# A change to a kernel

A Trainium2 kernel in raw Bass. Each change is traced through the code before it is run; then its result is given, and at the end why.

## The inputs

From the reference program:

~~~python
kernel_name = 'mk_seq_postln_d2_jaxref_r8_15b184'
~~~

The reference program's inputs, by name, type and shape:

~~~text
L0_attn_x: float32 [4, 1024, 128]
L0_attn_Wqkv: float32 [384, 128]
L0_attn_Wout: float32 [128, 128]
L0_ffn_Wg: float32 [8, 128]
L0_ffn_W1: float32 [8, 256, 128]
L0_ffn_W2: float32 [8, 256, 128]
L0_ffn_W3: float32 [8, 128, 256]
L1_attn_w_qkv: float32 [384, 128]
L1_attn_w_out: float32 [128, 128]
L1_attn_b_out: float32 [128]
L1_ffn_rW1: float32 [128, 256]
L1_ffn_rb1: float32 [256]
L1_ffn_rW2: float32 [256, 4]
L1_ffn_rb2: float32 [4]
L1_ffn_We1: float32 [4, 128, 512]
L1_ffn_be1: float32 [4, 512]
L1_ffn_We2: float32 [4, 512, 128]
L1_ffn_be2: float32 [4, 128]
~~~

## The kernel

This version passes the check below. Parts that the changes do not touch are left out, as marked.

~~~python
from contextlib import ExitStack
import numpy as np
import concourse.bass as bass
from concourse import mybir
ALU = mybir.AluOpType
ACT = mybir.ActivationFunctionType
AXX = mybir.AxisListType.X
F32 = mybir.dt.float32
F32R = mybir.dt.float32r
U32 = mybir.dt.uint32
P = 128
B, T, D, H = 4, 1024, 128, 16
DK = D // H
NTOK = B * T
CH = 512
TPC = CH // P
CPB = T // CH
KT = T // P
NT = NTOK // P
HG = 4
G = H // HG
NG = B * G
SLOT = 32
E0, F0 = 8, 256
E1, F1 = 4, 512
NH = E0 * F0 // P
assert NH == E1 * F1 // P
# ... lines 28 to 33 left out
PAIRS = KT * HG
# ... lines 35 to 38 left out
def steps_of(causal):
    out = []
    for qc in range(CPB):
        for kt in range(KT if not causal else (qc + 1) * TPC):
            q0 = max(qc * CH, kt * P) if causal else qc * CH
            out.append([qc, kt, q0, (qc + 1) * CH - q0, False])
        out[-1][4] = True
    return out
class Causal:
    def __init__(self, sem):
        self.n = 0
        self.steps = steps_of(True)
        self.S = len(self.steps)
# ... lines 52 to 54 left out
        self.loads = 4 * HG
        self.stacks_loaded = [sem(f"l0_stacks_loaded{p}") for p in range(2)]
        self.zeroed = sem("l0_zeroed")
# ... lines 58 to 78 left out
class Full:
# ... lines 80 to 82 left out
    def __init__(self, sem):
        self.n = 1
        self.steps = steps_of(False)
        self.S = len(self.steps)
        assert self.S % NP == 0 and self.S * PAIRS_STEP == PAIRS
        self.last = [s for s, x in enumerate(self.steps) if x[4]]
        self.E = HG * self.S
        self.gap = HG * (self.last[0] + 1)
        self.zeroed = sem("l1_zeroed")
        self.loads = 1 + HG
# ... lines 93 to 96 left out
        self.negmax_ready = [sem(f"l1_negmax_ready{h}") for h in range(CPB)]
        self.aug_kept = [sem(f"l1_aug_kept{h}") for h in range(CPB)]
        self.aug_loaded = [[sem(f"l1_aug_loaded{p}{h}") for h in range(CPB)] for p in range(2)]
# ... lines 100 to 122 left out
class Chain:
# ... lines 124 to 127 left out
    def link(self, ins, apart=None):
# ... lines 129 to 131 left out
        if apart is not None:
            self.eng.sem_inc(apart, 1)
def build_program(nc, d, out):
    with ExitStack() as ctx:
# ... lines 136 to 139 left out
        bank = [ctx.enter_context(nc.psum_tensor(f"bank{i}", [P, CH], F32)) for i in range(4)]
        score = [ctx.enter_context(nc.psum_tensor(f"score{i}", [P, 2, CH], F32)) for i in range(NS)]
# ... lines 142 to 146 left out
        expert_row = sb("expert_row", [2 * E0, E0, P], F32R)
        iota8 = sb("iota8", [P, E0])
        w_qkv0 = sb("w_qkv0", [P, 3, P])
        w_qkv1 = sb("w_qkv1", [P, 5, P])
        w_o = [sb(f"w_o{n}", [P, D]) for n in range(2)]
        b_o1 = sb("b_o1", [P, D])
        wg = sb("wg", [P, E0])
        w3 = sb("w3", [P, NH, P])
        rw1 = sb("rw1", [P, F0])
        rb1 = sb("rb1", [P, 2])
        rw2 = sb("rw2", [P, 2, E1])
        rb2 = sb("rb2", [P, E1])
        be1 = sb("be1", [P, NH])
        be2 = sb("be2", [2 * E0, D])
        x_tm = sb("x_tm", [P, NT, D])
        v_all = sb("v_all", [P, NT, D])
        o_tm = sb("o_tm", [P, NT, D])
        st6 = sb("st6", [P, 2, TPC, 6])
        mv = sb("mv", [P, 2, TPC, 2])
        rstd = sb("rstd", [P, 2, TPC])
        mhalf = sb("mhalf", [P, TPC])
        sc8 = sb("sc8", [P, TPC, 8])
        mx8 = sb("mx8", [P, TPC, 8])
        ix8 = sb("ix8", [P, TPC, 8], U32)
        ixf = sb("ixf", [P, TPC, 8])
        lead = sb("lead", [P, TPC])
        e_sm = sb("e_sm", [P, TPC, E1])
        p12 = sb("p12", [P, 2, TPC])
        gts = sb("gts", [P, 2, TPC, 8])
        g_halves = sb("g_halves", [P, TPC, 2 * E0])
        with ExitStack() as overlay:
            def osb(name, shape, dt=F32):
# ... lines 179 to 184 stand in the diff
            o_rcp = osb("o_rcp", [P, TPC, HG])
# ... lines 186 to 197 stand in the diff
            ot = osb("ot", [P, CH])
            gate_bc = [osb(f"gate_bc{i}", [P, CH]) for i in range(2)]
            act_s = [osb(f"act_s{i}", [P, CH]) for i in range(2)]
            lin_u = [osb(f"lin_u{i}", [P, CH]) for i in range(2)]
# ... lines 202 to 214 stand in the diff
                rot = [layer_only.enter_context(nc.sbuf_tensor(f"rot{i}", [P, CH], F32)) for i in range(4)]
            with ExitStack() as layer_only:
                rh = layer_only.enter_context(nc.sbuf_tensor("rh", [P, 2, CH], F32))
                we2 = layer_only.enter_context(nc.sbuf_tensor("we2", [P, NH, P], F32))
        q_scr0 = nc.dram_tensor("q_scr0", [B, 2, P, T], F32, kind="Internal").ap()
        k_scr0 = nc.dram_tensor("k_scr0", [B, 2, P, T], F32, kind="Internal").ap()
        q_scr1 = nc.dram_tensor("q_scr1", [B, H, SLOT, T], F32, kind="Internal").ap()
        k_scr1 = nc.dram_tensor("k_scr1", [B, H, 3 * DK + 2, T], F32, kind="Internal").ap()
        aug_scr = nc.dram_tensor("aug_scr", [2, CPB, P, SLOT], F32, kind="Internal").ap()
        const_loaded = sem("const_loaded")
        w_loaded = sem("w_loaded")
        raw_loaded = [sem(f"raw_loaded{k}") for k in range(2)]
        we2_loaded = sem("we2_loaded")
        rope_loaded = sem("rope_loaded")
        rows_ready = sem("rows_ready")
        w_upper = sem("w_upper")
        w_lower = sem("w_lower")
        fills = sem("fills")
        apart = sem("apart")
        FILLS = 1
        apart_pool = sem("apart_pool")
        first_loaded = sem("first_loaded")
        pads_set = sem("pads_set")
        pads_stored = sem("pads_stored")
        layers = [Causal(sem), Full(sem)]
        class Stage:
            def __init__(self, n):
                self.x_turned = sem(f"st{n}_x_turned")
                self.xt_ready = sem(f"st{n}_xt_ready")
                self.qkv_ready = sem(f"st{n}_qkv_ready")
                self.halves_hi = sem(f"st{n}_halves_hi")
                self.halves_lo = sem(f"st{n}_halves_lo")
                self.v_saved = sem(f"st{n}_v_saved")
                self.stored = sem(f"st{n}_stored")
                self.done = sem(f"st{n}_done")
                if n == 0:
                    self.x_in = [sem(f"st0_x_in{p}") for p in range(2)]
                    self.pair_stored = [sem(f"st0_pair_stored{p}") for p in range(2)]
# ... lines 253 to 263 left out
                self.gate_t = sem(f"st{n}_gate_t")
# ... lines 265 to 294 left out
        stages = [Stage(n) for n in range(3)]
# ... lines 296 to 302 left out
        x_tiles = d["x"].rearrange("(t p) c -> p t c", p=P)
# ... lines 304 to 312 left out
        def pe_scores(pe, L, i, p, s):
# ... lines 314 to 316 left out
            for hp in range(HG // 2):
# ... lines 318 to 322 left out
        def pe_values(pe, L, i, p, s):
# ... lines 324 to 327 left out
            if kt == 0:
                pe.wait_ge(L.o_free, CPB * i + qc + 1)
            for j in range(HG):
                last = nc.tensor.matmul(bank[qc][SLOT * j:SLOT * (j + 1), q0 - qc * CH:q0 - qc * CH + w],
# ... lines 332 to 334 left out
        def pe_round(pe, L, i, p, prev, nxt):
            for s in range(L.S):
# ... lines 337 to 340 left out
                if prev and s == L.norm_prev:
                    pe_norm(pe, L, CPB * i - 1, L.job_norm_prev(i))
                if s == L.norm_0:
                    pe_norm(pe, L, CPB * i, L.job_norm_0(i))
        def pe_causal(pe, L):
# ... lines 346 to 348 left out
            with pe.Fori(0, NG // 2 - 1) as u:
# ... lines 350 to 352 left out
            pe_norm(pe, L, CPB * NG - 1, 2 * NG - 1)
        def act_exp(act, L, i, s):
            w = L.steps[s][3]
            act.wait_ge(L.pv_done, i * L.S + s + 1)
            for hp in range(HG // 2):
# ... lines 358 to 365 left out
        def act_causal(act, L):
# ... lines 367 to 369 left out
            with act.Fori(0, NG // 2 - 1) as u:
# ... lines 371 to 374 left out
        def dve_clip(dve, L, i, s):
            qc, kt, q0, w, _ = L.steps[s]
            for hp in range(HG // 2):
# ... lines 378 to 386 left out
        def dve_divide(turned, tile, g):
            c = dve_chain[0]
            t4 = turned.rearrange("p (t j c) -> p t j c", t=TPC, j=HG)
            dst = o_tm[:, bass.ds(tile, TPC), bass.ds(g * HG * DK, HG * DK)].rearrange("p t (j c) -> p t j c", c=DK)
            c.link(nc.vector.reciprocal(o_rcp[:, :, :], t4[:, :, :, DK]))
            c.link(nc.vector.tensor_tensor(dst, t4[:, :, :, 0:DK],
                                           o_rcp[:, :, :, None].broadcast_to([P, TPC, HG, DK]), ALU.mult))
        def dve_norm(dve, L, job, tile, g):
            dve.wait_ge(L.spare_ready, job + 1)
            dve_divide(bank[3][:, :], tile, g)
            dve.sem_inc(L.spare_free, 1)
            dve.sem_inc(L.normed, 1)
        def causal_links(L, prev, nxt):
            return 2 * (1 + prev) + sum(2 * (L.steps[s][2] == L.steps[s][1] * P)
                                        for s in range(0 if nxt else AHEAD, L.S))
        def dve_round(dve, L, i, prev, nxt):
            b, g = bg(i)
            for s, (qc, kt, q0, w, last_step) in enumerate(L.steps):
                if last_step:
                    dve.wait_ge(L.pv_done, NP + i * L.S + s + 1)
                    nc.vector.tensor_copy(o_sb[:, :], bank[qc][:, :]).then_inc(L.o_saved, 1)
                    dve.wait_ge(L.o_saved, CPB * i + qc + 1)
                    dve.sem_inc(L.o_free, 1)
                ahead = L.around(i, s + AHEAD, prev, nxt)
                if ahead:
                    dve_clip(dve, L, *ahead)
                if prev and s == L.norm_prev:
                    pb, pg = bg(i - 1)
                    dve_norm(dve, L, L.job_norm_prev(i), pb * KT + TPC, pg)
                if s == L.norm_0:
                    dve_norm(dve, L, L.job_norm_0(i), b * KT, g)
        def dve_fill_values(dve, L):
            for p in range(2):
                nc.vector.memset(v_st[p][:, :, :, :], 0.0).then_inc(fills, 1)
            dve.wait_ge(fills, FILLS + 4 * L.n + 2)
            for p in range(2):
# ... lines 423 to 429 stand in the diff
            total = c.n
            per = causal_links(L, True, True)
            with dve.Fori(0, NG // 2 - 1) as u:
                for k in range(2):
                    c.at(total + (2 * u + k) * per)
                    dve_round(dve, L, 2 * u + 1 + k, True, True)
                    assert c.n == per
            total += (NG - 2) * per
            c.at(total)
            dve_round(dve, L, NG - 1, True, False)
            dve_norm(dve, L, 2 * NG - 1, (B - 1) * KT + TPC, G - 1)
        def pool_stage_v(pool, L, i, p):
# ... lines 442 to 451 stand in the diff
                    pool_stage_v(pool, L, 2 * u + p + 2, p)
        def pool_causal(pool, L):
# ... lines 454 to 465 stand in the diff
                r = SLOT * j
                for t in range(2):
                    rt = slice(r + 2 * DK * t, r + 2 * DK * (t + 1))
                    sp.dma_start(k_st[p][rt, j, :].bitcast(F32), halves(k_scr0, 0, 2)).then_inc(L.stacks_loaded[p], 16)
                    sp.dma_start(q_st[p][rt, :].bitcast(F32),
                                 halves(q_scr0, t, 1).broadcast_to([2, DK, T])).then_inc(L.stacks_loaded[p], 16)
        def sp_store_pads(sp):
            sp.wait_ge(pads_set, 1)
            for c in range(3 * DK, SLOT):
                sp.dma_start(q_scr1[:, :, c, :].rearrange("b h n -> (b h) n"),
                             pad_rows[:, :]).then_inc(pads_stored, 16)
            sp.wait_ge(pads_set, 2)
            for c in range(3 * DK, 3 * DK + 2):
# ... lines 479 to 487 stand in the diff
            sp.dma_start(x_tm[:, :, :], x_tiles).then_inc(w_loaded, 16)
            sp.dma_start(b_o1[:, :], d["b_o1"].broadcast_to([P, D])).then_inc(w_loaded, 16)
            sp.dma_start(rb2[:, :], d["rb2"].broadcast_to([P, E1])).then_inc(w_loaded, 16)
            with sp.Fori(0, NG // 2 - 1) as u:
                for k in range(2):
                    i = 2 * u + 2 + k
                    sp.wait_ge(L.scores_ready, 2 * (i - 1) * L.S)
                    sp_load_causal(sp, L, i, k)
            sp.wait_ge(pads_stored, 16 * (DK + 2))
        def rows_of(j):
            r = ROWS * (j * SLOT // ROWS)
            return r, slice(r, r + ROWS)
        def pe_half_pair(pe, L, i, p, m, half, pos, slot):
            if half == 0 and (not isinstance(pos, int) or pos > 1):
                pe.wait_ge(L.ring_free, pos - 1)
            qt, j = m // HG, PAIR_HEADS[m % HG]
            r, rows = rows_of(j)
            ins = nc.tensor.matmul(ring[slot][:, half, :], q_st[p][rows, qt * P:(qt + 1) * P],
                                   k_st[p][rows, j, half * CH:(half + 1) * CH], start=True, stop=True,
                                   tile_position=(r, 0))
            if half == 1:
                ins.then_inc(L.ring_ready, 1)
        def pe_full_norm(pe, L, chunk, pos, slot):
            pe.wait_ge(L.o_saved, chunk + 1)
            pe.wait_ge(L.ring_free, pos - 1)
            for t in range(TPC):
                last = nc.tensor.transpose(ring[slot][:, 0, t * P:(t + 1) * P], o_sb[:, t * P:(t + 1) * P],
                                           ident[:, :])
            last.then_inc(L.ring_ready, 1)
        def pe_score(pe, L, i, p, e):
            s, j = e // HG, e % HG
# ... lines 519 to 527 left out
        def pe_full_values(pe, L, i, p, s):
            qc, kt, q0, w, last_step = L.steps[s]
            pe.wait_ge(L.exp_done, L.E * i + HG * (s + 1))
            if s == 0:
                pe.wait_ge(L.v_staged, i + 1)
            if kt == 0 and (qc > 0 or not isinstance(i, int) or i > 0):
                pe.wait_ge(L.o_saved, CPB * i + qc)
            for j in range(HG):
# ... lines 536 to 539 left out
        def pe_full_round(pe, L, i, p, prev, nxt):
            k = 0
            base = L.ring_base(i)
            for s in range(L.S):
# ... lines 544 to 546 left out
                for j in range(HG):
                    if ahead:
                        pe_score(pe, L, ahead[0], ahead[1], HG * ahead[2] + j)
# ... lines 550 to 556 left out
                if prev and s == L.NORM_PREV:
                    pe_full_norm(pe, L, CPB * i - 1, base + k, L.ring_slot(i, k))
                    k += 1
                if s == L.NORM_0:
                    pe_full_norm(pe, L, CPB * i, base + k, L.ring_slot(i, k))
                    k += 1
            return base + k, L.ring_slot(i, k)
        def pe_full(pe, L):
            pe.wait_ge(L.stacks_loaded[0], 16 * L.loads)
            for m in range(L.FIRST):
                for half in range(CPB):
                    pe_half_pair(pe, L, 0, 0, m, half, m, m % 2)
            for e in range(HG * AHEAD):
                pe_score(pe, L, 0, 0, e)
            pe_full_round(pe, L, 0, 0, False, True)
            with pe.Fori(0, NG // 2 - 1) as u:
# ... lines 573 to 575 left out
            pe_full_norm(pe, L, CPB * NG - 1, pos, slot)
        def act_full_exp(act, L, i, s):
            act.wait_ge(L.pv_done, i * L.S + s + 1)
            for j in range(HG):
                e = HG * s + j
# ... lines 581 to 601 left out
        def act_full(act, L):
# ... lines 603 to 605 left out
            with act.Fori(0, NG // 2 - 1) as u:
# ... lines 607 to 609 left out
        def dve_pair(dve, L, m, pos, slot):
            qt, j = m // HG, PAIR_HEADS[m % HG]
# ... lines 612 to 626 left out
        def dve_full_norm(dve, L, tile, g, pos, slot):
            dve.wait_ge(L.ring_ready, pos + 1)
            dve_divide(ring[slot][:, 0, :], tile, g)
            dve.sem_inc(L.ring_free, 1)
            dve.sem_inc(L.normed, 1)
        def dve_full_round(dve, L, i, prev, nxt):
# ... lines 633 to 635 left out
            for s in range(L.S):
                for up, m in L.pairs_at(s, nxt):
                    dve_pair(dve, L, m, base + k, L.ring_slot(i, k))
                    if (m + 1) % (PAIRS // CPB) == 0:
                        dve_negmax(dve, L, i + up, (m + 1) // (PAIRS // CPB) - 1, base + k)
                    k += 1
                if prev and s == L.NORM_PREV:
                    pb, pg = bg(i - 1)
                    dve_full_norm(dve, L, pb * KT + TPC, pg, base + k, L.ring_slot(i, k))
                    k += 1
                if s == L.NORM_0:
                    dve_full_norm(dve, L, b * KT, g, base + k, L.ring_slot(i, k))
                    k += 1
            return base + k, L.ring_slot(i, k)
        def full_links(prev, nxt):
            return 2 * (1 + nxt) + 2 * (1 + prev)
        def dve_full(dve, L):
            c = dve_chain[0] = Chain(dve, L.chain)
            dve_fill_values(dve, L)
            for m in range(L.FIRST):
                dve_pair(dve, L, m, m, m % 2)
                if m == PAIRS // CPB - 1:
                    dve_negmax(dve, L, 0, 0, m)
            dve_full_round(dve, L, 0, False, True)
            total = c.n
            per = full_links(True, True)
            with dve.Fori(0, NG // 2 - 1) as u:
                for k in range(2):
                    c.at(total + (2 * u + k) * per)
                    dve_full_round(dve, L, 2 * u + 1 + k, True, True)
                    assert c.n == per
            c.at(total + (NG - 2) * per)
            pos, slot = dve_full_round(dve, L, NG - 1, True, False)
            dve_full_norm(dve, L, (B - 1) * KT + TPC, G - 1, pos, slot)
# ... lines 670 to 676 stand in the diff
                r = SLOT * j
                sp.dma_start(k_st[p][r:r + 3 * DK + 2, j, :].bitcast(F32),
                             k_scr1[bass.ds(b, 1), bass.ds(g * HG + j, 1), :, :].rearrange("b h c n -> (b h) c n")
                             ).then_inc(L.stacks_loaded[p], 16)
            sp.dma_start(q_st[p][:, :].bitcast(F32),
                         q_scr1[bass.ds(b, 1), bass.ds(g * HG, HG), :, :].rearrange("b h c n -> (b h) c n")
                         ).then_inc(L.stacks_loaded[p], 16)
        def sp_load_aug(sp, L, i, p, half):
            sp.wait_ge(L.negmax_ready[half], i + 1)
            sp.dma_start(aug_scr[p, half, :, :], negmax_t[:, half, :]).then_inc(L.aug_kept[half], 16)
            sp.wait_ge(L.aug_kept[half], 16 * (i + 1))
            kept = aug_scr[p, half, :, :].rearrange("(x h j t) n -> h j t x n", x=P // SLOT, h=2, j=HG)
            for k in range(2):
                r = 3 * DK + k
                sp.dma_start(q_st[p][r:r + SLOT * (HG - 1) + 1:SLOT, half * CH:(half + 1) * CH].bitcast(F32),
                             kept[k]).then_inc(L.aug_loaded[p][half], 16)
        def sp_full(sp, L):
            for p in range(2):
                sp.wait_ge(L.zeroed, p + 1)
                sp_load_full(sp, L, p, p)
            sp_load_aug(sp, L, 0, 0, 0)
            sp_load_aug(sp, L, 0, 0, 1)
            sp_load_aug(sp, L, 1, 1, 0)
            with sp.Fori(0, NG // 2 - 1) as u:
                for k in range(2):
                    i = 2 * u + 2 + k
                    sp.wait_ge(L.scores_ready, L.E * (i - 1))
                    sp_load_full(sp, L, i, k)
                    sp_load_aug(sp, L, i - 1, 1 - k, 1)
                    sp_load_aug(sp, L, i, k, 0)
            sp_load_aug(sp, L, NG - 1, 1, 1)
# ... lines 708 to 718 left out
        def sp_store_halves(sp, st, c, b, hh):
            sp.wait_ge(st.halves_lo, 2 * (c + 1))
            sp.wait_ge(st.halves_hi, 2 * (c + 1))
            for a, scr, order in ((0, q_scr1, "hhl"), (1, k_scr1, "hlh")):
                for t, what in enumerate(order):
                    src = qk_hi[a] if what == "h" else qk_lo[a]
                    dst = scr[bass.ds(b, 1), :, DK * t:DK * (t + 1), hh * CH:(hh + 1) * CH].rearrange(
# ... lines 726 to 728 left out
        def sp_store_pair(sp, st, c, b, hh):
            sp.wait_ge(st.halves_lo, 2 * (c + 1))
            sp.wait_ge(st.halves_hi, 2 * (c + 1))
            for a, scr in ((0, q_scr0), (1, k_scr0)):
                for t, half in enumerate((qk_hi, qk_lo)):
                    dst = scr[bass.ds(b, 1), t, :, hh * CH:(hh + 1) * CH].rearrange("b c n -> (b c) n")
                    sp.dma_start(dst, half[2 * hh + a][:, :]).then_inc(st.pair_stored[hh], 16)
        PAIR = 4 * 16
# ... lines 737 to 743 left out
        SPC = NH
        n_exp = [E0, E1]
# ... lines 746 to 751 left out
        def pe_hidden(pe, st, c, par, n, layer):
# ... lines 753 to 757 left out
            for k in range(2 if layer == 0 else 1):
                for a, (w, x) in enumerate(((w_hi[k], x_hi[par]), (w_lo[k], x_hi[par]), (w_hi[k], x_lo[par]))):
# ... lines 760 to 762 left out
        def pe_gate_rows(pe, st, c, e, layer):
            if e == 0:
                pe.wait_ge(st.gate_t, c + 1)
            pe.wait_ge(st.gbc_saved, c * n_exp[layer] + e + 1)
            nc.tensor.matmul(bank[1][:, :], expert_row[:, e, :], gate_t[:, :], start=True,
                             stop=True).then_inc(st.gbc_ready, 1)
        def pe_beside(pe, st, n, back, front, par, layer):
            pl = plan[layer]
            if back is not None:
# ... lines 772 to 779 left out
                for k, at in enumerate((pl.q, pl.k)):
                    if n == at:
# ... lines 782 to 784 left out
                        for a in range(2):
                            last = nc.tensor.matmul(bank[2 + a][:, :], w_qkv1[:, 2 * k + a, :], xt2[:, :],
                                                    start=True, stop=True)
                        last.then_inc(st.qk_ready, 1)
                if n == pl.v:
                    pe.wait_ge(st.rot_done, 2 * back + 2)
                    for t in range(TPC):
                        last = nc.tensor.matmul(bank[2][:, slice_of(t)], xt2[:, slice_of(t)], w_qkv1[:, 4, :],
                                                start=True, stop=True)
                    last.then_inc(st.v_ready, 1)
            if front is not None:
# ... lines 796 to 798 left out
                if n == pl.o_proj:
                    pe.wait_ge(st.ot_ready, front + 1)
                    if layer == 0 and back is not None:
                        pe.wait_ge(st.v_saved, back + 1)
# ... lines 803 to 806 left out
                if n == pl.x_turn:
                    pe.wait_ge(st.norm, front + 1)
                    pe_turn_tiles(bank[3], xs[par]).then_inc(st.x_turned, 1)
                if n == pl.hidden:
                    pe.wait_ge(st.xt_ready, front + 1)
                    pe.wait_ge(st.x_upper, front + 1)
                    for f in range(2):
                        last = nc.tensor.matmul(bank[2 + f][:, :], rw1[:, slice_of(f)], xt[0][:, :], start=True,
                                                stop=True)
                    last.then_inc(st.router_h, 1)
                if n == pl.router:
                    if layer == 0:
                        pe.wait_ge(st.xt_ready, front + 1)
                        for t in range(TPC):
                            last = nc.tensor.matmul(bank[2][:, t * 8:t * 8 + 8], xt[0][:, slice_of(t)], wg[:, :],
# ... lines 822 to 829 left out
                if n == pl.g_turn:
                    pe.wait_ge(st.gates, front + 1)
                    for t in range(TPC):
                        last = nc.tensor.transpose(bank[3][0:2 * E0, slice_of(t)], g_halves[:, t, :], ident[:, :])
# ... lines 834 to 836 left out
        def pe_chunk(pe, st, c, par, back, front, layer):
            per = SPC // n_exp[layer]
            w = w3 if layer == 0 else we2
            for n in range(SPC):
# ... lines 841 to 849 left out
                if n == 0:
                    pe.wait_ge(st.y_saved, c + 1)
                    if layer == 1:
                        nc.tensor.matmul(bank[0][:, :], be2[:, :], gate_t[:, :].bitcast(F32), start=True, stop=False)
# ... lines 854 to 856 left out
        def pe_end(pe, st, layer):
            pe.wait_ge(rows_ready, 1)
# ... lines 859 to 866 left out
            with pe.Fori(0, B - 1) as u:
                pe_chunk(pe, st, 2 * u + 1, 1, 2 * u, 2 * u + 2, layer)
                pe_chunk(pe, st, 2 * u + 2, 0, 2 * u + 1, 2 * u + 3, layer)
            pe_chunk(pe, st, 2 * B - 1, 1, 2 * B - 2, None, layer)
            for n in range(SPC):
                pe_beside(pe, st, n, 2 * B - 1, None, 0, layer)
        def act_beside(act, st, n, back, front, par, layer):
            pl = plan[layer]
            if back is not None:
                if n == pl.x2_turn:
                    act.wait_ge(st.xt2_turned, back + 1)
                    nc.scalar.activation(xt2[:, :], bank[2][:, :], ACT.Copy).then_inc(st.xt2_ready, 1)
                if layer == 0 and n in (pl.k, pl.v):
                    a = 0 if n == pl.k else 1
                    act.wait_ge(st.rot_sum, 2 * back + a + 1)
                    act.wait_ge(st.done, back + 1)
                    nc.scalar.activation(qk_hi[a][:, :].bitcast(F32R), rot[2 * a][:, :],
                                         ACT.Copy).then_inc(st.halves_hi, 1)
            if front is not None:
# ... lines 886 to 888 left out
                if n == pl.x_turn:
                    act.wait_ge(st.x_turned, front + 1)
                    nc.scalar.activation(xt[0][:, :], bank[3][:, :], ACT.Copy).then_inc(st.xt_ready, 1)
# ... lines 892 to 903 left out
                if n == pl.g_turn:
                    act.wait_ge(st.gates_turned, front + 1)
                    nc.scalar.activation(gate_t[:, :], bank[3][0:2 * E0, :], ACT.Copy).then_inc(st.gate_t, 1)
# ... lines 907 to 928 left out
        def act_end(act, st, layer):
            for n in range(SPC):
                act_beside(act, st, n, None, 0, 0, layer)
                if n == plan[layer].o_turn:
                    for k in range(2 if layer == 0 else 1):
                        act.wait_ge(raw_loaded[k], 16 * (layer + 1) if k == 0 else 16)
                        nc.scalar.activation(w_hi[k][:, :], w_raw[k][:, :], ACT.Copy).then_inc(w_upper, 1)
            act_chunk(act, st, 0, 0, None, 1, layer)
            with act.Fori(0, B - 1) as u:
                act_chunk(act, st, 2 * u + 1, 1, 2 * u, 2 * u + 2, layer)
                act_chunk(act, st, 2 * u + 2, 0, 2 * u + 1, 2 * u + 3, layer)
            act_chunk(act, st, 2 * B - 1, 1, 2 * B - 2, None, layer)
            for n in range(SPC):
                act_beside(act, st, n, 2 * B - 1, None, 0, layer)
# ... lines 943 to 989 left out
        def dve_spread(ch, st):
            ch.link(nc.vector.tensor_tensor(
                gts[:, :, :, :], iota8[:, None, None, :].broadcast_to([P, 2, TPC, E0]),
                ixf[:, :, 0:2].rearrange("p t k -> p k t")[:, :, :, None].broadcast_to([P, 2, TPC, E0]),
                ALU.is_equal))
            ch.link(nc.vector.tensor_tensor(gts[:, :, :, :], gts[:, :, :, :],
                                            p12[:, :, :, None].broadcast_to([P, 2, TPC, E0]), ALU.mult))
            ch.link(nc.vector.tensor_tensor(gts[:, 0, :, :], gts[:, 0, :, :], gts[:, 1, :, :], ALU.add))
            ch.link(nc.vector.tensor_copy(g_halves[:, :, 0:E0].bitcast(F32R), gts[:, 0, :, :]))
            nc.vector.tensor_tensor(g_halves[:, :, E0:2 * E0].bitcast(F32R), gts[:, 0, :, :], g_halves[:, :, 0:E0],
                                    ALU.subtract).then_inc(st.gates, 1)
        def dve_beside(dve, st, n, back, front, par, layer):
            pl = plan[layer]
            fc, bc = dve_front[0], dve_back[0]
            if back is not None:
                if n == pl.y_turn:
                    bc.at(back * BACK_LINKS)
                    dve.wait_ge(st.y_turned, back + 1)
                    bc.link(nc.vector.tensor_tensor(res[1][:, :, :], xs[par][:, :, :],
                                                    bank[3][:, :].rearrange("p (t c) -> p t c", c=D), ALU.add))
                    dve_stats(bc, res[1], 1, st.stats2)
                    assert bc.n == BACK_LINKS
                if n == pl.norm2:
                    dve.wait_ge(st.rstd2, back + 1)
                    if layer == 1:
                        dve.wait_ge(st.done, back + 1)
                    dve.sem_inc(apart, 1)
                    dve_normalise(res[1], x_out, 1).then_inc(st.norm2, 1)
                    if layer == 0:
                        dve.wait_ge(st.norm2, back + 1)
                        dve.sem_inc(apart, 1)
                        nc.vector.tensor_copy(x_tm[:, bass.ds(back * TPC, TPC), :],
                                              x_out[:, :, :]).then_inc(st.x_kept, 1)
                for a, at in enumerate((pl.q, pl.k)):
                    if n == at:
                        dve.wait_ge(st.qk_ready, 2 * back + a + 1)
                        half = slice(par * CH, (par + 1) * CH)
# ... lines 1027 to 1029 left out
                if n == pl.v:
                    dve.wait_ge(st.v_ready, back + 1)
                    dve.sem_inc(apart, 1)
                    nc.vector.tensor_copy(v_all[:, bass.ds(back * TPC, TPC), :],
                                          bank[2][:, :].rearrange("p (t c) -> p t c", c=D)).then_inc(st.v_saved, 1)
# ... lines 1035 to 1038 left out
            if front is not None:
                if n == pl.o_turn - 1:
                    nc.vector.tensor_copy(os_[:, :, :], o_tm[:, bass.ds(front * TPC, TPC), :]).then_inc(st.o_in, 1)
                if n == pl.o_proj:
                    fc.at(front * FRONT_LINKS[layer] + layer)
                    dve.wait_ge(st.o_proj, front + 1)
                    dve.sem_inc(apart, 1)
                    fc.link(nc.vector.tensor_tensor(res[0][:, :, :], x_tm[:, bass.ds(front * TPC, TPC), :],
                                                    bank[2][:, :].rearrange("p (t c) -> p t c", c=D), ALU.add))
                    if layer == 1:
                        fc.link(nc.vector.tensor_tensor(res[0][:, :, :], res[0][:, :, :],
                                                        b_o1[:, None, :].broadcast_to([P, TPC, D]), ALU.add))
                    dve_stats(fc, res[0], 0, st.stats)
                if n == pl.norm:
                    dve.wait_ge(st.rstd, front + 1)
                    dve_normalise(res[0], xs[par], 0).then_inc(st.norm, 1)
                if n == pl.x_turn:
                    dve.wait_ge(st.x_upper, front + 1)
                    nc.vector.tensor_tensor(x_lo[par][:, :], xt[0][:, :], x_hi[par][:, :].bitcast(F32),
# ... lines 1058 to 1088 left out
        def dve_end(dve, st, layer):
# ... lines 1090 to 1092 left out
            for n in range(SPC):
                dve_beside(dve, st, n, None, 0, 0, layer)
                if n == plan[layer].norm:
                    for k in range(2 if layer == 0 else 1):
                        dve.wait_ge(w_upper, 2 * layer + k + 1)
                        nc.vector.tensor_tensor(w_lo[k][:, :], w_raw[k][:, :], w_hi[k][:, :].bitcast(F32),
# ... lines 1099 to 1102 left out
            with dve.Fori(0, B - 1) as u:
                dve_chunk(dve, st, 2 * u + 1, 1, 2 * u, 2 * u + 2, layer)
                dve_chunk(dve, st, 2 * u + 2, 0, 2 * u + 1, 2 * u + 3, layer)
            dve_chunk(dve, st, 2 * B - 1, 1, 2 * B - 2, None, layer)
            for n in range(SPC):
                dve_beside(dve, st, n, 2 * B - 1, None, 1, layer)
        def pool_rstd(pool, pc, wait, sig, k, val):
            pool.wait_ge(wait, val)
            pool.sem_inc(apart_pool, 1)
            pc.link(nc.gpsimd.tensor_scalar(rstd[:, k, :], mv[:, k, :, 1], EPS, None, ALU.add))
            nc.gpsimd.tensor_tensor(rstd[:, k, :], rstd[:, k, :], mhalf[:, :], ALU.pow).then_inc(sig, 1)
        def pool_back(pool, pc, st, c, layer):
            pool_rstd(pool, pc, st.stats2, st.rstd2, 1, c + 1)
            if layer == 0:
                for a in range(2):
                    pool.wait_ge(st.rot_done, 2 * c + a + 1)
                    nc.gpsimd.tensor_tensor(rot[2 * a][:, :], rot[2 * a][:, :], rot[2 * a + 1][:, :],
                                            ALU.add).then_inc(st.rot_sum, 1)
        def pool_end(pool, st, layer):
            pc = Chain(pool, st.pool_chain)
            for c in range(2):
                pool_rstd(pool, pc, st.stats, st.rstd, 0, c + 1)
            with pool.Fori(0, 2 * B - 2) as c:
                pc.at(2 + 2 * c)
                pool_back(pool, pc, st, c, layer)
                pool_rstd(pool, pc, st.stats, st.rstd, 0, c + 3)
            for c in (2 * B - 2, 2 * B - 1):
                pc.at(2 + 2 * (2 * B - 2) + c - (2 * B - 2))
                pool_back(pool, pc, st, c, layer)
        @block.sync
        def _(sp):
            def load_x(c):
                sp.dma_start(xs[c % 2][:, :, :], x_tiles[:, bass.ds(c * TPC, TPC), :]).then_inc(st.x_in[c % 2], 16)
            st = stages[0]
            for t, name in FIRST:
                sp.dma_start(t[tuple(slice(None) for _ in t.shape)], d[name]).then_inc(first_loaded, 16)
            load_x(0)
# ... lines 1140 to 1157 stand in the diff
                sp.dma_start(w_raw[k][:, :], d[name]).then_inc(raw_loaded[k], 16)
            sp.dma_start(rope_a[:, :], d["rope_a"]).then_inc(rope_loaded, 16)
            sp.dma_start(rope_b[:, :], d["rope_b"]).then_inc(rope_loaded, 16)
            st = stages[1]
            with sp.Fori(0, B) as b:
                for hh in range(2):
                    c = 2 * b + hh
                    sp_store_halves(sp, st, c, b, hh)
                    sp.wait_ge(st.stored, STORES * (c + 1))
                    sp.wait_ge(st.v_saved, c + 1)
                    sp.wait_ge(st.x_kept, c + 1)
                    sp.sem_inc(st.done, 1)
            sp_full(sp, layers[1])
            sp.wait_ge(layers[1].normed, CPB * NG)
            sp.dma_start(w_raw[0][:, :], d["we1"]).then_inc(raw_loaded[0], 16)
            sp.dma_start(we2[:, :, :], d["we2"]).then_inc(we2_loaded, 16)
            st = stages[2]
            with sp.Fori(0, 2 * B) as c:
                sp.wait_ge(st.norm2, c + 1)
                sp.dma_start(out_tiles[:, bass.ds(c * TPC, TPC), :], x_out[:, :, :]).then_inc(st.stored, 16)
                sp.wait_ge(st.stored, 16 * (c + 1))
                sp.sem_inc(st.done, 1)
# ... lines 1180 to 1188 stand in the diff
            pool_full(pool, layers[1])
            pool_end(pool, stages[2], 1)
        @block.scalar
        def _(act):
            st = stages[0]
            with act.Fori(0, B) as u:
                for par in range(2):
                    c = 2 * u + par
                    act.wait_ge(st.x_turned, c + 1)
                    nc.scalar.activation(xt[par][:, :], bank[3 - par][:, :], ACT.Copy).then_inc(st.xt_ready, 1)
                    act.wait_ge(st.qkv_ready, c + 1)
                    act.wait_ge(st.pair_stored[par], PAIR * (u + 1))
                    for a in range(2):
                        nc.scalar.activation(qk_hi[2 * par + a][:, :].bitcast(F32R), hbank[2 * par + a],
# ... lines 1203 to 1210 stand in the diff
            act.wait_ge(stages[1].done, 2 * B + 1)
            act_full(act, layers[1])
            act_end(act, stages[2], 1)
        @block.vector
        def _(dve):
            dve.sem_inc(layers[0].exp_done, NS)
            dve.sem_inc(layers[0].o_free, 2)
            dve.sem_inc(layers[0].spare_free, 1)
            for L in layers:
                dve.sem_inc(L.pv_done, NP)
            for layer, st in enumerate(stages[1:]):
                dve.sem_inc(st.s_done, h_banks[layer])
                dve.sem_inc(st.gbc_saved, 1)
                dve.sem_inc(st.y_saved, 1)
                dve.sem_inc(st.done, 1)
            dve.sem_inc(stages[1].u_done, NS)
# ... lines 1227 to 1233 stand in the diff
                    c = 2 * u + par
                    dve.wait_ge(st.qkv_ready, c + 1)
                    for a in range(2):
                        dve.wait_ge(st.halves_hi, 2 * c + a + 1)
                        nc.vector.tensor_tensor(qk_lo[2 * par + a][:, :].bitcast(F32R), hbank[2 * par + a],
                                                qk_hi[2 * par + a][:, :], ALU.subtract).then_inc(st.halves_lo, 1)
# ... lines 1240 to 1247 stand in the diff
            dve_end(dve, stages[1], 0)
            dve.wait_ge(stages[1].done, 2 * B + 1)
            dve_full(dve, layers[1])
            dve.wait_ge(layers[1].normed, CPB * NG)
            dve_end(dve, stages[2], 1)
        @block.tensor
        def _(pe):
            pe.wait_ge(first_loaded, 16 * len(FIRST))
            st = stages[0]
            with pe.Fori(0, B) as u:
                for par in range(2):
                    c = 2 * u + par
                    pe.wait_ge(st.x_in[par], 16 * (u + 1))
                    pe_turn_tiles(bank[3 - par], xs[par]).then_inc(st.x_turned, 1)
                    pe.wait_ge(st.xt_ready, c + 1)
                    pe.wait_ge(st.v_saved, c + 1)
                    pe_qkv(st, w_qkv0, xt[par], par)
            pe.wait_ge(st.v_saved, 2 * B + 2)
            pe.wait_ge(const_loaded, ALL_CONSTS)
            pe_causal(pe, layers[0])
            pe.wait_ge(w_loaded, ALL_W)
            pe_end(pe, stages[1], 0)
            pe.wait_ge(stages[1].done, 2 * B + 1)
            pe_full(pe, layers[1])
            pe_end(pe, stages[2], 1)
_IN_NAMES = ["x", "ident", "tri", "expert_row", "iota8", "w_qkv0", "w_qkv1", "w_o0", "w_o1", "rope_a",
             "rope_b", "b_o1", "wg", "w1", "w2", "w3", "rw1", "rb1", "rw2", "rb2", "we1", "be1", "we2", "be2"]
def _layout(i):
    f = np.float32
    a = {k: np.asarray(v) for k, v in i.items()}
    c = np.ascontiguousarray
    o = {"x": a["L0_attn_x"].reshape(NTOK, D), "ident": np.eye(P, dtype=f)}
    o["tri"] = np.triu(np.ones((P, P), f))
    er = np.zeros((2 * E0, E0, P), f)
    for e in range(E0):
        er[e, e] = er[E0 + e, e] = 1
    o["expert_row"] = er
    o["iota8"] = np.tile(np.arange(E0, dtype=f), (P, 1))
    w = a["L0_attn_Wqkv"].reshape(3, P, D)
    o["w_qkv0"] = c(w.transpose(2, 0, 1))
    w = a["L1_attn_w_qkv"].reshape(3, H, DK // 2, 2, D)
    rows = [np.concatenate([w[s, :, :, t], w[s, :, :, t]], axis=1).reshape(P, D) for s in range(2) for t in range(2)]
# ... lines 1290 to 1292 left out
    ang = np.outer(np.arange(T, dtype=f), inv).astype(f)
    cos, sin = np.cos(ang).astype(f).T, np.sin(ang).astype(f).T
    o["rope_a"] = c(np.tile(np.concatenate([cos, sin]), (H, 1)))
    o["rope_b"] = c(np.tile(np.concatenate([-sin, cos]), (H, 1)))
    o["w_o0"] = c(a["L0_attn_Wout"].T)
    o["w_o1"] = c(a["L1_attn_w_out"].T)
    o["b_o1"] = a["L1_attn_b_out"].reshape(1, D)
    o["wg"] = c(a["L0_ffn_Wg"].T)
    o["w1"] = c(a["L0_ffn_W1"].transpose(2, 0, 1)).reshape(P, NH * P)
    o["w2"] = c(a["L0_ffn_W2"].transpose(2, 0, 1)).reshape(P, NH * P)
    o["w3"] = c(a["L0_ffn_W3"].transpose(2, 0, 1).reshape(F0 // P, P, E0, D).transpose(1, 2, 0, 3).reshape(P, NH, D))
    o["rw1"] = a["L1_ffn_rW1"]
    o["rb1"] = c(a["L1_ffn_rb1"].reshape(2, P).T)
    o["rw2"] = c(a["L1_ffn_rW2"].reshape(2, P, E1).transpose(1, 0, 2))
    o["rb2"] = a["L1_ffn_rb2"].reshape(1, E1)
    o["we1"] = c(a["L1_ffn_We1"].transpose(1, 0, 2)).reshape(P, NH * P)
    o["be1"] = c(a["L1_ffn_be1"].reshape(NH, P).T)
    o["we2"] = c(a["L1_ffn_We2"].reshape(NH, P, D).transpose(1, 0, 2))
    o["be2"] = np.zeros((2 * E0, D), f)
    o["be2"][0:E1] = o["be2"][E0:E0 + E1] = a["L1_ffn_be2"]
    return {k: c(o[k]) for k in _IN_NAMES}
def kernel(**inputs):
# ... lines 1315 to 1319 left out
    out = nc.dram_tensor("out_dram", (NTOK, D), F32, kind="ExternalOutput").ap()
    build_program(nc, aps, out)
    r = _run(nc, [arrays], core_ids=[0])
    return np.asarray(r.results[0]["out_dram"]).reshape(B, T, D)
~~~

## The check

Each version is built for the chip and then run in the instruction-level simulator with its race detector on. The run must end, and the outputs must be finite and agree with the reference within bounds. A version can fail by a data race, a semaphore race, a deadlock, NaN or inf, wrong values, a read of memory that it has not written, or a refusal by the build. The simulator fills memory that was never written with NaN and refuses most reads of bytes that still belong to an earlier tile. The race detector takes semaphore waits and drains, with what follows from them, as order. Queue order serves between TensorE's matmuls and transposes, except in the row-tile case below; on another engine it does not order a compute instruction's write after an earlier compute instruction's read, whatever the distance. It also counts as data races, when nothing orders them, two engines on one PSUM bank and 32-partition quadrant, reads included; two matmuls from different row tiles of one tiling mode into one bank and quadrant; and two Pool instructions in which different Q7 cores both read or both write the same 16 partitions, the cores being counted from each operand's start partition. A wait on an engine's compute instruction covers its earlier compute instructions. Most reads of SBUF or PSUM bytes last written under another tensor's name are refused, padding included.

## Change 1, to the kernel above

~~~diff
--- before.py
+++ after.py
@@ -179,6 +179,7 @@
                 return overlay.enter_context(nc.sbuf_tensor(name, shape, dt))
             k_st = [osb(f"k_st{p}", [P, HG, T], F32R) for p in range(2)]
             q_st = [osb(f"q_st{p}", [P, T], F32R) for p in range(2)]
+            pad_rows = osb("pad_rows", [HG * H, T])
             v_st = [osb(f"v_st{p}", [P, KT, HG, SLOT]) for p in range(2)]
             probs = [osb(f"probs{p}", [P, HG, CH]) for p in range(NP)]
             o_sb = osb("o_sb", [P, CH])
@@ -186,12 +187,11 @@
             negmax = osb("negmax", [P, CPB, HG, TPC])
             negmax2 = osb("negmax2", [P, CPB, 2, HG * TPC])
             negmax_t = osb("negmax_t", [P, CPB, SLOT])
-            pad_rows = osb("pad_rows", [HG * H, T])
         with ExitStack() as overlay:
-            xs = [osb(f"xs{i}", [P, TPC, D]) for i in range(2)]
+            w_raw = [osb(f"w_raw{k}", [P, NH * P]) for k in range(2)]
+            w_hi = [osb(f"w_hi{k}", [P, NH * P], F32R) for k in range(2)]
+            w_lo = [osb(f"w_lo{k}", [P, NH * P], F32R) for k in range(2)]
             x_out = osb("x_out", [P, TPC, D])
-            xt = [osb(f"xt{i}", [P, CH]) for i in range(2)]
-            xt2 = xt[1]
             x_hi = [osb(f"x_hi{i}", [P, CH], F32R) for i in range(2)]
             x_lo = [osb(f"x_lo{i}", [P, CH], F32R) for i in range(2)]
             os_ = osb("os_", [P, TPC, D])
@@ -202,13 +202,13 @@
             hid = [osb(f"hid{i}", [P, CH]) for i in range(2)]
             y_sb = osb("y_sb", [P, CH])
             res = [osb(f"res{i}", [P, TPC, D]) for i in range(2)]
+            gate_t = osb("gate_t", [2 * E0, CH], F32R)
+            xs = [osb(f"xs{i}", [P, TPC, D]) for i in range(2)]
+            xt = [osb(f"xt{i}", [P, CH]) for i in range(2)]
+            xt2 = xt[1]
             qk_hi = [osb(f"qk_hi{i}", [P, CH]) for i in range(4)]
             qk_lo = [osb(f"qk_lo{i}", [P, CH]) for i in range(4)]
             expert_raw = osb("expert_raw", [2 * E0, E0, P])
-            gate_t = osb("gate_t", [2 * E0, CH], F32R)
-            w_raw = [osb(f"w_raw{k}", [P, NH * P]) for k in range(2)]
-            w_hi = [osb(f"w_hi{k}", [P, NH * P], F32R) for k in range(2)]
-            w_lo = [osb(f"w_lo{k}", [P, NH * P], F32R) for k in range(2)]
             with ExitStack() as layer_only:
                 rope_a = layer_only.enter_context(nc.sbuf_tensor("rope_a", [P, T], F32))
                 rope_b = layer_only.enter_context(nc.sbuf_tensor("rope_b", [P, T], F32))
@@ -423,7 +423,6 @@
                 nc.vector.memset(v_st[p][:, :, :, DK:DK + 1], 1.0).then_inc(fills, 1)
         def dve_causal(dve, L):
             c = dve_chain[0] = Chain(dve, L.chain)
-            dve_fill_values(dve, L)
             for s in range(AHEAD):
                 dve_clip(dve, L, 0, s)
             dve_round(dve, L, 0, False, True)
@@ -442,10 +441,11 @@
             b, g = bg(i)
             src = v_all[:, bass.ds(b * KT, KT), bass.ds(g * HG * DK, HG * DK)].rearrange("p t (j c) -> p t j c", c=DK)
             nc.gpsimd.tensor_copy(v_st[p][:, :, :, 0:DK], src).then_inc(L.v_staged, 1)
-        def pool_values(pool, L):
+        def pool_first_values(pool, L):
             pool.wait_ge(fills, FILLS + 4 * (L.n + 1))
             for p in range(2):
                 pool_stage_v(pool, L, p, p)
+        def pool_next_values(pool, L):
             with pool.Fori(0, NG // 2 - 1) as u:
                 for p in range(2):
                     pool.wait_ge(L.pv_done, NP + (2 * u + p + 1) * L.S)
@@ -454,12 +454,15 @@
             for p in range(2):
                 nc.gpsimd.memset(k_st[p][:, :, :].bitcast(F32), 0.0).then_inc(L.zeroed, 1)
             nc.gpsimd.memset(pad_rows[:, :], 0.0).then_inc(pads_set, 1)
+            pool.wait_ge(stages[0].v_saved, 2 + CPB)
+            pool_first_values(pool, L)
+            pool.wait_ge(stages[0].v_saved, 2 * B + 2)
             pool.wait_ge(pads_stored, 16 * DK)
             nc.gpsimd.memset(pad_rows[:, :], 1.0).then_inc(pads_set, 1)
-            pool_values(pool, L)
-        def sp_load_causal(sp, L, i, p):
+            pool_next_values(pool, L)
+        def sp_load_causal(sp, L, i, p, heads=range(HG)):
             b, g = bg(i)
-            for j in range(HG):
+            for j in heads:
                 def halves(scr, first, n):
                     return scr[bass.ds(b, 1), first:first + n, bass.ds(g * HG * DK + j * DK, DK), :].rearrange(
                         "b t c n -> (b t) c n")
@@ -479,9 +482,6 @@
                 sp.dma_start(k_scr1[:, :, c, :].rearrange("b h n -> (b h) n"),
                              pad_rows[:, :]).then_inc(pads_stored, 16)
         def sp_causal(sp, L):
-            for p in range(2):
-                sp.wait_ge(L.zeroed, p + 1)
-                sp_load_causal(sp, L, p, p)
             sp_store_pads(sp)
             for t, name in WEIGHTS:
                 sp.dma_start(t[tuple(slice(None) for _ in t.shape)], d[name]).then_inc(w_loaded, 16)
@@ -670,7 +670,8 @@
         def pool_full(pool, L):
             for p in range(2):
                 nc.gpsimd.memset(k_st[p][:, :, :].bitcast(F32), 0.0).then_inc(L.zeroed, 1)
-            pool_values(pool, L)
+            pool_first_values(pool, L)
+            pool_next_values(pool, L)
         def sp_load_full(sp, L, i, p):
             b, g = bg(i)
             for j in range(HG):
@@ -1140,18 +1141,23 @@
             load_x(1)
             for t, name in CONSTS:
                 sp.dma_start(t[tuple(slice(None) for _ in t.shape)], d[name]).then_inc(const_loaded, 16)
-            with sp.Fori(0, B - 1) as b:
+            for b in range(B):
                 for hh in range(2):
                     c = 2 * b + hh
                     sp_store_pair(sp, st, c, b, hh)
-                    sp.wait_ge(st.x_turned, c + 1)
-                    sp.dma_start(xs[hh][:, :, :],
-                                 x_tiles[:, bass.ds((c + 2) * TPC, TPC), :]).then_inc(st.x_in[hh], 16)
-            for hh in range(2):
-                sp_store_pair(sp, st, 2 * (B - 1) + hh, B - 1, hh)
+                    if b < B - 1:
+                        sp.wait_ge(st.x_turned, c + 1)
+                        sp.dma_start(xs[hh][:, :, :],
+                                     x_tiles[:, bass.ds((c + 2) * TPC, TPC), :]).then_inc(st.x_in[hh], 16)
+                    if 2 <= c < 6:
+                        i = (c - 2) // 2
+                        if c == 2:
+                            for k in range(2):
+                                sp.wait_ge(st.pair_stored[k], PAIR * 2)
+                        sp.wait_ge(layers[0].zeroed, i + 1)
+                        sp_load_causal(sp, layers[0], i, i, (0, 1) if c % 2 == 0 else (2, 3))
             for hh in range(2):
                 sp.wait_ge(st.pair_stored[hh], PAIR * (B + 1))
-            sp.sem_inc(st.done, 1)
             sp_causal(sp, layers[0])
             sp.wait_ge(layers[0].normed, CPB * NG)
             for k, name in enumerate(("w1", "w2")):
@@ -1180,9 +1186,6 @@
         @block.gpsimd
         def _(pool):
             nc.gpsimd.memset(mhalf[:, :], -0.5).then_inc(fills, 1)
-            pool.wait_ge(rows_ready, 1)
-            pool.wait_ge(stages[0].done, 1)
-            pool.wait_ge(stages[0].v_saved, 2 * B + 2)
             pool_causal(pool, layers[0])
             pool_end(pool, stages[1], 0)
             pool.wait_ge(stages[1].done, 2 * B + 1)
@@ -1203,8 +1206,6 @@
                                              ACT.Copy).then_inc(st.halves_hi, 1)
             act.wait_ge(const_loaded, ALL_CONSTS)
             nc.scalar.activation(expert_row[:, :, :], expert_raw[:, :, :], ACT.Copy).then_inc(rows_ready, 1)
-            act.wait_ge(rows_ready, 1)
-            act.wait_ge(stages[0].done, 1)
             act_causal(act, layers[0])
             act.wait_ge(w_loaded, ALL_W)
             act_end(act, stages[1], 0)
@@ -1227,7 +1228,7 @@
             for par in range(2):
                 dve.sem_inc(stages[0].pair_stored[par], PAIR)
             dve.sem_inc(stages[0].v_saved, 2)
-            dve.wait_ge(fills, FILLS)
+            dve_fill_values(dve, layers[0])
             st = stages[0]
             with dve.Fori(0, B) as u:
                 for par in range(2):
@@ -1240,8 +1241,6 @@
                     nc.vector.tensor_copy(v_all[:, bass.ds(c * TPC, TPC), :],
                                           bank[par][:, :].rearrange("p (t c) -> p t c", c=D)).then_inc(st.v_saved, 1)
             dve.wait_ge(const_loaded, ALL_CONSTS)
-            dve.wait_ge(rows_ready, 1)
-            dve.wait_ge(stages[0].done, 1)
             dve_causal(dve, layers[0])
             dve.wait_ge(w_loaded, ALL_W)
             dve.wait_ge(layers[0].normed, CPB * NG)
~~~

### Trace

1. Hunks in order.
 - `pad_rows` moves ahead of `v_st` in the first overlay; the second overlay puts `w_raw`, `w_hi`, `w_lo` first and `gate_t`, `xs`, `xt`, `qk_hi`, `qk_lo`, `expert_raw` late.
 - `dve_fill_values` moves from `dve_causal` to the DVE start, replacing `dve.wait_ge(fills, FILLS)`.
 - `pool_values` is split; the first staging waits `v_saved >= 2 + CPB`, later work `2 * B + 2`.
 - `sp_load_causal` gains `heads`; loads 0 and 1 move from `sp_causal` into stage 0.
 - `pool_full` calls both halves.
 - The SP `Fori` becomes a Python loop with the loads inside.
 - Pool, ACT and DVE lose their waits on `rows_ready` and `stages[0].done`; the `done` increment goes.

2. Layout, overlay one, bytes per partition: `k_st` 2 x 16 KiB is 0-32 KiB, `q_st` 32-40, `pad_rows` 40-44, `v_st` 44-52, then `probs` at 8 KiB each. `NP` is not printed, but `self.S % NP == 0` with S = 16 makes it a power of two. At NP = 4, `probs` ends at 84, `o_sb` at 86 KiB, and `o_rcp` through `negmax_t` take 704 bytes more.
 Overlay two: the three weight pairs take 0-48, `x_out` 48-50, `x_hi` 50-54, `x_lo` 54-58, `os_` 58-60, `ot` 60-62, `gate_bc` 62-66, `act_s` 66-70, `lin_u` 70-74, `hid` 74-78, `y_sb` 78-80, `res` 80-84, `gate_t` 84-86, `xs` 86-90, `xt` 90-94, `qk_hi` 94-102, `qk_lo` 102-110, `expert_raw` 110-114. Nothing is added, so space is unchanged.

3. Do early memsets and loads land on stage 0 buffers? They touch `k_st`, `q_st`, `pad_rows`, `v_st`: 0-52 KiB. Stage 0 uses `xs`, `xt`, `qk_*`, `expert_raw`, all from 86 KiB up. The weight bytes under them are loaded only after `layers[0].normed`. Disjoint, for any NP.

4. Can causal compute overwrite late stage 0 data, now that `done` is gone? The last stores may still read `qk_hi`/`qk_lo` at 94 KiB and above, and ACT may read `expert_raw` at 110. With NP = 4 or less, the first overlay ends at 86.7 KiB. Only the small tiles touch `xs[0]`; in this layer that is `o_rcp`, written by DVE after PE results. PE's last read of `xs` precedes its own `pe.wait_ge(st.v_saved, 2 * B + 2)`. Closed for these values; NP = 8 would not fit causal S = 4 + 8 = 12 with slot rotation, though no printed assertion states that.

5. Fills. Pool adds 1 for `mhalf`, DVE 2 for its zero memsets. The DVE wait is FILLS + 0 + 2 = 3, exactly all three, so losing the FILLS wait opens no alternative way to reach it. The ones memsets give 5. Pool's wait is FILLS + 4 = 5. It also covers `mhalf` for Pool's later `pow`. In layer 1 the values continue to 7 and 9 as before.

6. First value staging. `v_saved` starts at 2; chunks 0 and 1 bring it to 4, which is `2 + CPB`. Groups 0 and 1 of G = 4 are batch 0, hence `v_all` tiles 0-7, which is two chunks of TPC = 4. DVE then writes tiles 8 up: disjoint. Group 2 and later run after 10. Staging writes columns 0:DK after both memsets, and PE's v-stage path is untouched.

7. SP store and load order. At c = 2, `sp_store_pair` is issued before `sp.wait_ge(st.pair_stored[k], PAIR * 2)`. Could chunk 2's stores help meet 128 while chunk 0's are in flight? The Trainium skill's DMA page warns of exactly that for two DMAs sharing a semaphore. Chunk 2's stores first wait `halves_hi >= 6`, and ACT makes chunk 2's halves only after `act.wait_ge(st.pair_stored[par], PAIR * (u + 1))`, 128 at u = 1. At that time the only sources are the initial 64 and chunk 0's four stores of 16. So 128 is reached before chunk 2's stores issue. For k = 1, chunk 3 is not issued yet, so 64 + 64 come from chunk 1. Both waits imply batch 0 landed in the scratch tensors.

8. Trips: c = 0, 1 only store and refill x with chunks 2 and 3; c = 2 loads i = 0 heads 0, 1; c = 3 heads 2, 3; c = 4, 5 do i = 1; c = 6, 7 only store, refills having stopped at b = 3. Each head issues 4 DMAs, so 16 per stack, equal to `4 * HG`. `zeroed >= i + 1` precedes each load, so `k_st[i]` zeros land first. All 32 `q_st` rows of each slot are written. Other scratch writes go to batches 1-3. Loads from i = 2 follow `PAIR * (B + 1)` for both parities.

9. Deadlock? Pool's memsets wait on nothing. `pads_set` 1 precedes Pool's wait for v_saved 4, which needs PE, ACT, DVE and SP's opening loads. DVE's startup wait for 3 needs Pool's first memset alone. `pads_stored >= 128` is met by SP's eight stores (columns 24-31), which come after SP's stage 0 waits and await `pads_set >= 1`. Then ones are set, and SP's second wait follows. No cycle.

10. Bank handover without `done`. DVE waits `halves_hi` before its subtract, and then copies v with `v_saved`. PE's 10 therefore follows all stage 0 reads of `hbank` and the v banks, ACT's included. ACT enters causal work on a PE-produced semaphore, and DVE on ACT's `exp_done`. The entry lines of `pe_causal` and `act_causal` are left out, but the diff leaves them alone.

11. New weight aliases. `w_raw` loads follow `layers[0].normed >= CPB * NG`, after the last PE use of stacks and values. SP also finished `pads_stored >= 16 * (DK + 2)`; `w_lo[1]` over `pad_rows` and `v_st[0]` is written only after raw load and `w_upper`. `x_out`/`x_hi` over `v_st[1]` come after DVE's `normed` wait through the norm chain. Entering layer 1, every engine waits `stages[1].done >= 9`; SP raises it after the last chunk's stores, v and x copies, which follow PE's last weight reads. `k_st` and `v_st` are fully memset; `q_st` loads all 128 rows. Stage 2 repeats the order through `layers[1].normed`.

12. Last check: `qk_*` reuse in stage 1. SP's `pair_stored` 5 x PAIR wait precedes `normed` and the raw loads, which ACT and DVE await. Persistent `expert_row` still has `pe.wait_ge(rows_ready, 1)` in `pe_end`.

13. The riskiest access is the early read of batch 0's scratch under a shared store semaphore; ACT's `pair_stored` wait before chunk 2's halves closes it. What remains is the unprinted NP and entry waits. The forecast is a pass.

Verdict before the run: it passes the check (chance of passing: 86 in 100).

### Result

The version passed the check. It also gave the right result on a Trainium2 chip.

## Why change 1 passed

A near version failed with a data race:

~~~text
RaceCondition: Single-core race (core 0)
WRITE(xs0) without proper synchronization with prior op WRITE(pad_rows) which is Pool instruction #8, but this WRITE is only synchronized with Pool instructions through #4. The current op is SDMA packets on HWDGE queue of SP (qSPDynamicHW) engines 0,1,2,3,4,5,6,7,8,9,10,11,12,13,14,15 (#2 on engine 0).
Prior Instruction I-664 :  PL Memset out=[dt.float32@pad_rows_set:[[1024, 64], [1, 1024]]] mode=Const constant=0  update:S[pads_set]++1
[cut]
~~~

From that version to this one:

~~~diff
--- before.py
+++ after.py
@@ -180,4 +180,5 @@
             k_st = [osb(f"k_st{p}", [P, HG, T], F32R) for p in range(2)]
             q_st = [osb(f"q_st{p}", [P, T], F32R) for p in range(2)]
+            pad_rows = osb("pad_rows", [HG * H, T])
             v_st = [osb(f"v_st{p}", [P, KT, HG, SLOT]) for p in range(2)]
             probs = [osb(f"probs{p}", [P, HG, CH]) for p in range(NP)]
@@ -187,5 +188,4 @@
             negmax2 = osb("negmax2", [P, CPB, 2, HG * TPC])
             negmax_t = osb("negmax_t", [P, CPB, SLOT])
-            pad_rows = osb("pad_rows", [HG * H, T])
         with ExitStack() as overlay:
             w_raw = [osb(f"w_raw{k}", [P, NH * P]) for k in range(2)]
~~~

The easiest place to break is the removed handover. Pool no longer waits for `rows_ready` or `stages[0].done`, so `nc.gpsimd.memset(pad_rows[:, :], 0.0)` runs while stage 0 is still loading and turning `xs`. That is safe only if `pad_rows` shares no bytes with stage 0's buffers.

`pad_rows = osb("pad_rows", [HG * H, T])` now stands after `q_st`, at 40 to 44 KiB per partition. There it lies under `w_lo[1]`, whose source is loaded only after `layers[0].normed` and `sp_causal`'s last `pads_stored` wait. `xs[0]` is at 86 to 88 KiB.

In the near version `pad_rows` followed `negmax_t`. With `NP` = 4 that is about 82.7 to 86.7 KiB, crossing the first 704 bytes of `xs[0]`. The message names exactly this pair: the constant-0 Pool memset of `pad_rows` and an SP DMA into `xs0`. Its `#2 on engine 0` points to the opening `load_x(0)`, since a refill of `xs[0]` comes after both opening loads and four stores. No SP load of `xs` waits on `pads_set`, so neither order is enforced. Only the declaration's place differs between the two versions.

The rule comes from the check: two unordered writes to the same bytes are a race. The small tiles still crossing `xs[0]` are harmless where printed: `o_rcp` is written after PE's work, and PE passes `v_saved` 10 first.

The trace in hindsight. Step 3 decided it: the early writes end at 52 KiB and stage 0's buffers start at 86. Step 13 ranks the early scratch read as riskiest, whereas the near version failed on the layout; steps 2 and 3 had already closed that.

Step 4, "would not fit causal S", is a guess: the only divisibility assertion printed is in `Full`. The near message supports `NP` = 4: among divisors of 16, only 4 puts the old `pad_rows` across `xs[0]`. Step 11, "every engine waits `stages[1].done >= 9`": four do; SP raises it.

Steps 4 and 10 rested partly on left-out lines. The pass settles the doubts about `NP` and the causal entry waits for this program.

To carry over. When a change starts one phase's memsets or loads before the previous phase has ended, add up the byte ranges of both overlays and check that each early write misses every buffer the previous phase still uses.
